# A change to a kernel

A Trainium2 kernel in Tile for eight cores. Each change is traced through the code before it is run; then its result is given, and at the end why.

## The inputs

From the reference program:

~~~python
kernel_name = 'mk_conv_seq_d2_conv_nchw256_r2_6fe9de'
~~~

The reference program's inputs, by name, type and shape, before any split over the cores:

~~~text
x: bfloat16 [8, 128, 32, 32]
L0_conv_norm_w: bfloat16 [128]
L0_conv_norm_b: bfloat16 [128]
L0_conv_wq: bfloat16 [128, 128]
L0_conv_bq: bfloat16 [128]
L0_conv_wk: bfloat16 [128, 128]
L0_conv_bk: bfloat16 [128]
L0_conv_wv: bfloat16 [128, 128]
L0_conv_bv: bfloat16 [128]
L0_conv_wp: bfloat16 [128, 128]
L0_conv_bp: bfloat16 [128]
L1_conv_w1: bfloat16 [49, 32]
L1_conv_b1: bfloat16 [32]
L1_conv_w2: bfloat16 [32, 3]
L1_conv_b2: bfloat16 [3]
L1_conv_wr: bfloat16 [128, 128]
~~~

## The kernel

This version passes the check below.

~~~python
import numpy as np
import ml_dtypes
from concourse import mybir, bass
from concourse.replica_groups import get_cc_xor_peer_info
NP = 35
NQ = 4
ROWS = 126
NB = 11
def input_shard_spec():
    return {"x": (("core_a", "core_b", "hbm"), None, None, None)}
def _spectral():
    p = np.arange(NP)
    n = np.arange(32)
    c0 = 1 / np.sqrt(32 * NP)
    ph = 2 * np.pi * (p[:, None] / NP - n[None, :] / 32)
    interior = c0 * np.cos(ph[..., None] * np.arange(-15, 16)).sum(-1)
    e = ((-1.0) ** n) / np.sqrt(32)
    ac = np.cos(2 * np.pi * 16 * p / NP) / np.sqrt(NP)
    sn = np.sin(2 * np.pi * 16 * p / NP) / np.sqrt(NP)
    at = np.vstack([interior + ac[:, None] * e[None, :], e])
    return at, np.concatenate([sn, [0.0]]), e
def _split(value, n):
    rows = np.zeros((128, n))
    left = np.float32(value)
    for k in range(3):
        rows[k] = np.float32(ml_dtypes.bfloat16(left))
        left = np.float32(left - np.float32(rows[k, 0]))
    return rows
def _consts():
    at, sn, e = _spectral()
    p = np.arange(NP)
    offs = [(i, j) for i in range(-3, 4) for j in range(-3, 4)]
    half = [(i, j) for i, j in offs if i > 0 or (i == 0 and j >= 0)]
    fi = np.array([i for i, _ in half], float)
    fj = np.array([j for _, j in half], float)
    wt = np.array([1.0 if (i, j) == (0, 0) else 2.0 for i, j in half])
    early, mid, fp, fq = {}, {}, {}, {}
    early["ident"] = np.eye(128)
    early["ones"] = np.ones((128, 128))
    early["eps6"] = _split(1e-6, 128)
    early["mean"] = np.full((128, 1), 1 / 128)
    fold = np.zeros((128, 25))
    for k, (i, j) in enumerate(half):
        fold[offs.index((i, j)), k] = 1
        fold[offs.index((-i, -j)), k] = 1
    early["fold"] = fold
    tok = np.arange(1024)
    tn, tm = tok // 32, tok % 32
    ang = 2 * np.pi * (tn[:, None] * fi[None] + tm[:, None] * fj[None]) / 32
    fe = np.concatenate([
        np.cos(ang) / 32, np.sin(ang) / 32,
        at.T[tn, :] * e[tm][:, None],
        at.T[tm, :] * e[tn][:, None],
    ], axis=1)
    mid["fe"] = fe.reshape(8, 128, 122).transpose(1, 0, 2).reshape(128, 8 * 122)
    a144 = np.zeros((128, 144))
    for j in range(4):
        a144[j * 32:(j + 1) * 32, j * 36:(j + 1) * 36] = at.T
    mid["a144"] = a144
    fwd = np.zeros((128, ROWS))
    for j in range(3):
        fwd[j * 33:j * 33 + 32, j * 36:(j + 1) * 36] = at.T
        fwd[j * 33 + 32, j * 36:(j + 1) * 36] = -sn
    mid["fwd"] = fwd
    ext = np.zeros((128, 6, ROWS))
    for k in range(6):
        j, p0 = k // 2, 18 * (k % 2)
        ext[j * 33:j * 33 + 32, k, 108:126] = at.T[:, p0:p0 + 18]
        ext[j * 33 + 32, k, 108:126] = -sn[p0:p0 + 18]
    mid["ext"] = ext.reshape(128, 6 * ROWS)
    mid["snq"] = np.tile(sn[None], (128, 1))
    fx = np.zeros((128, 1024))
    fx[0:36] = at[:, tn] * e[tm][None]
    fx[36:72] = at[:, tm] * e[tn][None]
    s2 = sn[:NP] ** 2
    cko = np.zeros((128, ROWS))
    ck = np.zeros((128, 3, 36))
    for t in range(3):
        a = 2 * np.pi * (fi[:, None] * p[None] + fj[:, None] * t) / NP
        ck[0:25, t, :NP] = np.cos(a)
        ck[25:50, t, :NP] = np.sin(a)
        ck[0:25, t, 35] = np.cos(a) @ s2
        ck[25:50, t, 35] = np.sin(a) @ s2
    cko[:, 0:108] = ck.reshape(128, 108)
    cko[100, 108:126] = 1
    mid["ck"] = cko
    a = 2 * np.pi * fi[:, None] * p[None] / NP
    ck[50:75, 0, :NP] = np.cos(a)
    ck[75:100, 0, :NP] = np.sin(a)
    for h in range(2):
        m = np.zeros((128, ROWS))
        m[:, 108:126] = ck[:, 0, 18 * h:18 * h + 18]
        mid[f"cx{h}"] = m
    total = np.zeros((128, ROWS))
    total[0:25] = wt[:, None]
    total[100:103] = _split(1e-8, ROWS)[0:3]
    mid["total"] = total
    ai = 2 * np.pi * fi[:, None] * p[None] / NP
    aj = 2 * np.pi * fj[:, None] * p[None] / NP
    s35 = sn[:NP][None]
    L = np.zeros((128, 72))
    L[0:25, 0:35], L[25:50, 0:35] = np.cos(ai) * s35, np.sin(ai) * s35
    L[0:25, 36:71], L[25:50, 36:71] = np.cos(aj) * s35, np.sin(aj) * s35
    mid["kl"] = L
    mk = np.zeros((128, 72))
    mk[0:36, 36:72] = 1
    mk[36:72, 0:36] = 1
    mid["mask"] = mk
    rk = np.zeros((128, 86))
    b = 2 * np.pi * fj[:, None] * np.concatenate([3 * np.arange(NB), [33, 34, 35]])[None] / NP
    rk[0:25, 0:14] = wt[:, None] * np.cos(b)
    rk[25:50, 0:14] = -wt[:, None] * np.sin(b)
    rk[50:75, 13] = wt * (np.cos(aj) @ s2 - 1)
    rk[75:100, 13] = -wt * (np.sin(aj) @ s2)
    rk[100, 0:4] = 1
    R = np.zeros((50, 72))
    R[0:25, 0:35], R[25:50, 0:35] = np.cos(ai) * s35, -np.sin(ai) * s35
    R[0:25, 36:71], R[25:50, 36:71] = np.cos(aj) * s35, -np.sin(aj) * s35
    rk[0:50, 14:86] = np.concatenate([wt, wt])[:, None] * R
    mid["rk"] = rk
    ee = np.zeros((108, 12, 32))
    for q in range(36):
        j = q % 3
        ee[j * 36:(j + 1) * 36, q // 3, :] = -sn[q] * np.outer(sn, e)
    ee[72:108, 11, :] += at
    inv = ee[:, :, :, None] * at[35][None, None, None, :]
    for q in range(NP):
        j = q % 3
        inv[j * 36:(j + 1) * 36, q // 3] += at[:, :, None] * at[q][None, None, :]
    inv[107, 11] = 0
    inv = inv.reshape(108, 12, 1024)
    full = np.zeros((ROWS, NB, 1024))
    full[0:108] = inv[:, 0:NB]
    for k in range(4):
        full[108:126, k] = fx[18 * k:18 * k + 18]
    for k in range(6):
        full[108:126, 4 + k] = inv[18 * k:18 * k + 18, 11]
    inv = full.reshape(ROWS, NB, NQ, 1024 // NQ).transpose(0, 2, 1, 3).reshape(ROWS, NB * 1024)
    g8 = np.zeros((128, 128))
    for g in range(16):
        g8[g * 8:(g + 1) * 8, g * 8:(g + 1) * 8] = 1 / 8
    fp["g8"] = g8
    G = np.zeros((128, 3))
    for h in range(4):
        G[h * 25:(h + 1) * 25, 0] = -0.25 * (fi ** 2 + fj ** 2)
        G[h * 25:(h + 1) * 25, 1] = 0.25 * (fj ** 2 - fi ** 2)
        G[h * 25:(h + 1) * 25, 2] = 0.25 * 2 * fi * fj
    fq["g"] = G
    fp["zero1"] = np.zeros((128, 1))
    fq["mhalf"] = np.full((128, 1), -0.5)
    fq["eps8"] = np.full((128, 1), 1e-8)
    fq["tiny"] = np.full((128, 1), 2.0 ** -100)
    return early, mid, inv, fp, fq
def _pack(d, dt):
    off, cols, o = {}, [], 0
    for k, v in d.items():
        off[k] = (o, v.shape[1])
        cols.append(v)
        o += v.shape[1]
    return np.ascontiguousarray(np.concatenate(cols, axis=1).astype(dt)), off
def kernel(tc, ins, outs):
    nc = tc.nc
    bf, f32, i32 = mybir.dt.bfloat16, mybir.dt.float32, mybir.dt.int32
    AF, OP = mybir.ActivationFunctionType, mybir.AluOpType
    AX = mybir.AxisListType.X
    ET = mybir.EngineType
    V, A, P, G = nc.vector, nc.scalar, nc.tensor, nc.gpsimd
    out = outs[0]
    S = 128 ** -0.5
    QW = 1024 // NQ
    early, mid, inv, fp, fq = _consts()
    c1, o1 = _pack(early, ml_dtypes.bfloat16)
    c2, o2 = _pack(mid, ml_dtypes.bfloat16)
    cf, of = _pack(fp, np.float32)
    cg, og = _pack(fq, np.float32)
    d1 = nc.inline_tensor(c1, name="cst1")
    d2 = nc.inline_tensor(c2, name="cst2")
    d3 = nc.inline_tensor(cf, name="cstf")
    d5 = nc.inline_tensor(cg, name="cstg")
    d4 = nc.inline_tensor(np.ascontiguousarray(inv.astype(ml_dtypes.bfloat16)), name="csti")
    with tc.sbuf_pool(name="sb", bufs=1) as sb, tc.psum_pool(name="ps", bufs=1) as ps:
        uid = [0]
        def T(shape, dt=bf, name=None):
            uid[0] += 1
            return sb.tile(shape, dt, name=f"{name or 't'}_{uid[0]}")
        high = [ps.tile([128, 512], f32, name=f"p{k}", offset=2048 * k) for k in range(4, 8)]
        bank = [ps.tile([128, 512], f32, name=f"w{k}", offset=2048 * k)[:] for k in range(4)]
        pair = []
        low = []
        def B(b, c0=0, c1=512):
            if b < 4:
                return bank[b][:, c0:c1]
            return high[b - 4][:, c0:c1]
        def Bb(b, c0=0, c1=1024):
            return B(b, c0 // 2, c1 // 2).bitcast(bf)
        x = T([128, 1024], name="x")
        xsrc = ins["x"][:, :, :, :].rearrange("b c h w -> (b c) (h w)")
        wq, wk, wv, wp, wr = (T([128, 128], name=f"w{i}") for i in range(5))
        t1 = T([128, c1.shape[1]], name="c1")
        tf = T([128, cf.shape[1]], f32, name="cf")
        tg = T([128, cg.shape[1]], f32, name="cg")
        t2 = T([128, c2.shape[1]], name="c2")
        ti = T([ROWS, NB * 1024], name="ci")
        junk = T([128, 512], name="junk")
        ma = T([1, 33], name="ma")
        w2r = T([33, 3], name="w2r")
        w2x = T([33, 4], name="w2x")
        vp = T([128, 8, 129], name="vp")
        w1 = T([49, 32], name="w1")
        kas = T([72, 4, ROWS], name="kas")
        def C(k):
            if k in o1:
                o, w = o1[k]
                return t1[:, o:o + w]
            o, w = o2[k]
            return t2[:, o:o + w]
        def F(k):
            if k in of:
                o, w = of[k]
                return tf[:, o:o + w]
            o, w = og[k]
            return tg[:, o:o + w]
        ident, ones = C("ident"), C("ones")
        def vec(eng, n, dt=bf):
            t = T([128, 1], dt, name=n)
            eng.dma_start(out=t[:], in_=ins[n][:].rearrange("(p o) -> p o", o=1))
            return t
        def warm(n, cols=512, bank=0):
            for _ in range(n):
                P.matmul(B(bank, 0, cols), junk[:, 0:128], junk[:, 0:cols], start=True, stop=True)
        def keep(n):
            for _ in range(n):
                P.matmul(B(3, 256, 512), junk[:, 0:128], junk[:, 0:256], start=False, stop=False, skip_group_check=True)
        order_all = {ET.PE, ET.Activation, ET.DVE, ET.Pool, ET.SP}
        sched = tc.manual_schedule(engines=order_all)
        sched.__enter__()
        zero = T([128, 1], f32, name="zero")
        V.memset(zero[:], 0.0)
        V.memset(junk[:], 0.0)
        A.preload_act_table_set("natural_log_exp_and_others")
        nc.sync.dma_start(out=x[:, 0:512], in_=xsrc[:, 0:512])
        A.dma_start(out=x[:, 512:1024], in_=xsrc[:, 512:1024])
        nc.sync.dma_start(out=wq[:], in_=ins["L0_conv_wq"][:, :])
        A.dma_start(out=tf[:], in_=d3[:, :])
        nc.sync.dma_start(out=t1[:], in_=d1[:, :])
        A.dma_start(out=wk[:], in_=ins["L0_conv_wk"][:, :])
        A.dma_start(out=w2r[0:32, :], in_=ins["L1_conv_w2"][:, :])
        A.dma_start(out=w2r[32:33, :], in_=ins["L1_conv_b2"][:].rearrange("(o p) -> o p", o=1))
        nw = vec(G, "L0_conv_norm_w", f32)
        nb = vec(G, "L0_conv_norm_b")
        bq = vec(G, "L0_conv_bq")
        nc.sync.dma_start(out=wp[:], in_=ins["L0_conv_wp"][:, :])
        nc.sync.dma_start(out=wv[:], in_=ins["L0_conv_wv"][:, :])
        bv = vec(nc.sync, "L0_conv_bv")
        bp = vec(nc.sync, "L0_conv_bp")
        nc.sync.dma_start(out=wr[:], in_=ins["L1_conv_wr"][:, :])
        half = T([128, 1], f32, name="half")
        G.memset(half[:], -0.5)
        G.memset(ma[:, 32:33], 1.0)
        G.memset(vp[:, :, 128:129], 1.0)
        G.dma_start(out=w1[:], in_=ins["L1_conv_w1"][:, :])
        G.dma_start(out=ma[:, 0:32], in_=ins["L1_conv_b1"][:].rearrange("(o p) -> o p", o=1))
        nc.sync.dma_start(out=tg[:], in_=d5[:, :])
        nc.sync.dma_start(out=t2[:], in_=d2[:, :])
        for k in range(NQ):
            nc.sync.dma_start(out=ti[:, NB * QW * k:NB * QW * (k + 1)], in_=d4[:, NB * QW * k:NB * QW * (k + 1)])
        st = T([128, 12], f32, name="st")
        mv = T([128, 3], f32, name="mv")
        for k in range(2):
            V.bn_stats(st[:, 6 * k:6 * k + 6], x[:, 512 * k:512 * k + 512])
        V.bn_aggr(mv[:, 0:2], st[:])
        V.scalar_tensor_tensor(mv[:, 1:2], mv[:, 0:1], mv[:, 0:1], mv[:, 1:2], OP.mult, OP.add)
        V.tensor_scalar_mul(mv[:, 2:3], mv[:, 0:1], -1.0)
        warm(7)
        wg = T([128, 128], name="wg")
        wgn = T([128, 128], name="wgn")
        xT = T([128, 8, 128], name="xT")
        def turn(j0, j1):
            for j in range(j0, j1):
                P.transpose(Bb(6, 128 * j, 128 * j + 128), x[:, 128 * j:128 * j + 128], ident)
        warm(1, bank=2)
        P.matmul(B(7, 1, 2), C("eps6")[0:3, :], ones[0:3, 0:1], start=True, stop=False, skip_group_check=True)
        P.matmul(B(7, 0, 3), F("g8"), mv[:], start=False, stop=True, skip_group_check=True)
        P.matmul(B(1, 0, 128), wq[:], wk[:], start=True, stop=True)
        A.copy(wg[:], B(1, 0, 128))
        A.activation(wgn[:], B(1, 0, 128), AF.Copy, scale=nw[:])
        turn(0, 4)
        wT = T([128, 128], name="wT")
        wpT = wT[:]
        P.transpose(Bb(4, 0, 128), wp[:], ident)
        A.copy(wpT, Bb(4, 0, 128))
        turn(4, 8)
        P.matmul(B(0, 0, 1), wg[:], nb[:], start=True, stop=False)
        P.matmul(B(0, 0, 1), wk[:], bq[:], start=False, stop=False)
        P.matmul(B(4, 256, 384), wv[:], wpT, start=True, stop=True)
        warm(4, 256, bank=2)
        veps = T([128, 1], f32, name="veps")
        V.tensor_scalar(veps[:], B(7, 0, 1), B(7, 2, 3), B(7, 1, 2), OP.mult, OP.add)
        nmean = T([128, 1], name="nmean")
        V.tensor_copy(nmean[:], B(7, 2, 3))
        rstd = T([128, 1], f32, name="rstd")
        G.tensor_tensor(rstd[:], veps[:], half[:], OP.pow)
        G.memset(kas[:], 0.0)
        kern = T([103, 1], name="kern")
        G.memset(kern[:], 1.0)
        G.tensor_copy(w2x[:, 0:3], w2r[:])
        G.tensor_scalar(w2x[:, 3:4], w2r[:, 2:3], -2.0, None, OP.mult)
        wpv = T([128, 128], name="wpv")
        A.copy(wpv[:], B(4, 256, 384))
        wpvn = T([128, 128], name="wpvn")
        A.activation(wpvn[:], B(4, 256, 384), AF.Copy, scale=nw[:])
        wga = T([128, 128], name="wga")
        V.tensor_scalar_mul(wga[:], wgn[:], rstd[:])
        ga = T([128, 1], f32, name="ga")
        V.tensor_mul(ga[:], rstd[:], nw[:])
        wpva = T([128, 128], name="wpva")
        P.matmul(B(0, 0, 1), wga[:], nmean[:], start=False, stop=True)
        P.matmul(B(2, 0, 256), wga[:], x[:, 0:256], start=True, stop=True)
        P.matmul(B(3, 0, 256), wga[:], x[:, 256:512], start=True, stop=True)
        gb = T([128, 1], name="gb")
        V.scalar_tensor_tensor(gb[:], nmean[:], ga[:], nb[:], OP.mult, OP.add)
        apb = T([128, 1], f32, name="apb")
        V.tensor_mul(apb[:], B(0, 0, 1), ga[:])
        V.tensor_scalar_mul(wpva[:], wpvn[:], rstd[:])
        h = T([128, 1024], name="h")
        V.tensor_scalar(h[:, 0:256], B(2, 0, 256), ga[:], apb[:], OP.mult, OP.add)
        A.activation(h[:, 256:512], B(3, 0, 256), AF.Identity, bias=apb[:], scale=ga[:])
        bias_bc = T([128, 128], name="bias")
        for k, (b, w) in enumerate(((gb[:], wpv[:]), (bv[:], wpT), (bp[:], ident))):
            P.matmul(B(7, 128, 256), b.to_broadcast([128, 128]), w, start=(k == 0), stop=(k == 2))
        wrT = T([128, 128], name="wrT")
        w1f = T([25, 32], name="w1f")
        P.matmul(B(7, 384, 416)[0:25, :], C("fold")[0:49, :], w1[:], start=True, stop=True)
        P.transpose(Bb(7, 896, 1024), wr[:], ident)
        V.tensor_copy(bias_bc[:], B(7, 128, 256))
        def project(k):
            for j in range(4):
                P.matmul(B((4, 5)[k], 128 * j, 128 * j + 128), x[:, 128 * (4 * k + j):128 * (4 * k + j) + 128], wpva[:],
                         start=True, stop=True)
            V.tensor_tensor(vp[:, 4 * k:4 * k + 4, 0:128], B((4, 5)[k]).rearrange("p (j c) -> p j c", j=4),
                            bias_bc[:].unsqueeze(1).to_broadcast([128, 4, 128]), OP.add)
        project(0)
        rr = T([128, 8], f32, name="rr")
        s_ = [T([128, 128], name=f"s{i}") for i in range(8)]
        E = [[T([128, 2, 512], name=f"E{ih}_{jp}") for jp in range(4)] for ih in range(2)]
        withx = (True, True, True, True, False, False, True, False)
        fe = C("fe")
        AV = ((4, 0), (4, 1), (4, 2), (5, 0), (6, 0), (6, 1), (5, 1), (4, 0))
        def av_ap(i, n=129):
            b, o = AV[i]
            return B(b, 129 * o, 129 * o + n)
        def scores_first():
            for jj in range(2):
                P.matmul(B(jj), x[:, 128 * jj:128 * jj + 128], h[:, 0:512], start=True, stop=True)
                A.activation(E[0][0][:, jj, :], B(jj), AF.Exp, bias=F("zero1"), scale=S)
        def scores(ih, jp, dg=None):
            for jj in range(2):
                j = 2 * jp + jj
                P.matmul(B(2 * (jp % 2) + jj), x[:, 128 * j:128 * j + 128], h[:, 512 * ih:512 * ih + 512],
                         start=True, stop=(dg is None))
                if dg is not None:
                    P.matmul(B(2 * (jp % 2) + jj), ones, dg[:].rearrange("p t c -> p (t c)"), start=False, stop=True)
            src = pair[jp % 2].rearrange("p (j i) -> p j i", j=2)
            for i0, i1 in ((0, 512),) if (ih, jp) != (1, 3) else ((0, 256), (256, 512)):
                A.activation(E[ih][jp][:, :, i0:i1], src[:, :, i0:i1], AF.Exp, bias=F("zero1"), scale=S)
        def values(ih, jp, ts=(0, 1, 2, 3), js=(0, 1)):
            turns = [(jj, t) for t in ts for jj in js]
            for jj, t in turns:
                i = 4 * ih + t
                first = jp == 0 and jj == 0 and i in (0, 3, 4, 7)
                P.matmul(av_ap(i), E[ih][jp][:, jj, 128 * t:128 * t + 128], vp[:, 2 * jp + jj, :],
                         start=first, stop=(jp == 3 and jj == 1), skip_group_check=True)
        def normalize(tiles):
            for i in tiles:
                if withx[i]:
                    V.scalar_tensor_tensor(s_[i][:], av_ap(i, 128), rr[:, i:i + 1], xT[:, i, :], OP.mult, OP.add)
                else:
                    A.activation(s_[i][:], av_ap(i, 128), AF.Copy, scale=rr[:, i:i + 1])
        def inverse_sums(i0, n):
            b, o = AV[i0]
            V.reciprocal(rr[:, i0:i0 + n], B(b, 129 * o, 129 * (o + n)).rearrange("p (k c) -> p k c", c=129)[:, :, 128])
        def pieces(i):
            return [s_[i][:]] + ([] if withx[i] else [xT[:, i, :]])
        def centre(tiles, last=7):
            for i in tiles:
                P.matmul(B(7, 0, 122), s_[i][:], fe[:, 122 * i:122 * i + 122], start=(i == 0), stop=(i == last))
        def centre_x():
            for k in range(8):
                if not withx[k]:
                    P.matmul(B(7, 0, 122), xT[:, k, :], fe[:, 122 * k:122 * k + 122], start=False, stop=False)
        U = [T([128, 12, 33], name=f"U{k}") for k in range(3)]
        Vt = T([99, 12, 128], name="Vt")
        xe = T([128, 72], name="xe")
        un = T([128, 1], f32, name="un")
        mag = T([128, 25], name="mag")
        sq = T([128, 50], f32, name="sq")
        m2 = T([128, 25], f32, name="m2")
        lm = T([128, 25], f32, name="lm")
        def along_w():
            for i in range(8):
                ap = B(i // 2, (i % 2) * 144, (i % 2) * 144 + 144)
                pc = pieces(i)
                for k, src in enumerate(pc):
                    P.matmul(ap, src, C("a144"), start=(i % 2 == 0 and k == 0), stop=(k == len(pc) - 1), skip_group_check=True)
        def magnitude_a():
            A.activation(sq[:], B(7, 0, 50), AF.Square, bias=F("zero1"))
            V.tensor_add(m2[:], sq[:, 0:25], sq[:, 25:50])
        def magnitude_b():
            V.tensor_copy(xe[:], B(7, 50, 122))
            V.tensor_copy(un[:], B(7, 85, 86))
            A.activation(lm[:], m2[:], AF.Ln, bias=F("tiny"))
            A.activation(mag[:], lm[:], AF.Exp, bias=F("zero1"), scale=0.5)
        scores_first()
        V.tensor_copy(w1f[:], B(7, 384, 416)[0:25, :])
        V.tensor_copy(wrT[:], Bb(7, 896, 1024))
        wrT = wrT[:]
        project(1)
        pair += [ps.tile([128, 1024], f32, name=f"pair{k}", offset=4096 * k)[:] for k in range(2)]
        bank[:] = [pair[k // 2][:, 512 * (k % 2):512 * (k % 2) + 512] for k in range(4)]
        scores(0, 1)
        values(0, 0, (0, 1, 2), (0,))
        scores(0, 2)
        values(0, 0, (0, 1, 2), (1,))
        P.matmul(B(7), wga[:], x[:, 512:1024], start=True, stop=True)
        V.tensor_scalar(h[:, 512:1024], B(7), ga[:], apb[:], OP.mult, OP.add)
        V.tensor_copy(xT[:], Bb(6).rearrange("p (j c) -> p j c", j=8))
        scores(0, 3)
        values(0, 0, (3,))
        values(0, 1)
        scores(1, 0)
        values(0, 2)
        scores(1, 1)
        values(0, 3)
        inverse_sums(0, 3)
        inverse_sums(3, 1)
        normalize((3, 0, 1, 2))
        scores(1, 2)
        values(1, 0, (0, 1))
        scores(1, 3)
        values(1, 0, (2, 3))
        values(1, 1, (0, 1))
        values(1, 2, (0, 1))
        values(1, 1, (2, 3))
        values(1, 3, (0, 1))
        inverse_sums(4, 2)
        normalize((4, 5))
        values(1, 2, (2, 3))
        values(1, 3, (2, 3))
        inverse_sums(6, 1)
        inverse_sums(7, 1)
        normalize((6, 7))
        centre((0, 1, 2, 3))
        centre_x()
        centre((4, 5, 6, 7))
        bad = T([128, 16], name="bad")
        G.tensor_scalar(bad[:, 0:8], rr[:], 1e-30, None, OP.is_lt)
        G.tensor_scalar(bad[:, 8:16], rr[:], 1e30, None, OP.is_gt)
        P.matmul(B(6, 448, 464)[0:1, :], ones[:, 0:1], bad[:], start=True, stop=True)
        flag_t = T([1, 8], i32, name="flag")
        V.tensor_reduce(flag_t[:, 0:1], B(6, 448, 464)[0:1, :], AX, OP.max)
        warm(2, 256, 5)
        magnitude_a()
        low.append(ps.tile([128, 2048], f32, name="low", offset=0))
        pair[:] = [low[0][:, 1024 * k:1024 * k + 1024] for k in range(2)]
        bank[:] = [low[0][:, 512 * k:512 * k + 512] for k in range(4)]
        cen = T([25, 1], name="cen")
        xs = T([72, 128], name="xs")
        hid = T([33, 1], name="hid")
        prv, pra = B(7, 4, 6)[0:100, :], B(5, 256, 258)[0:100, :]
        def u_evac(eng, k):
            src = low[0][:].rearrange("c (b x) -> c b x", b=4)[:, :, 0:288].rearrange("c b (n q) -> c q b n", q=36)[:, 12 * k:12 * k + 12]
            eng(U[k][:, :, 0:32].rearrange("c q (b n) -> c q b n", b=4), src)
        VB, XB, RB = (0, 5, 6), (5, 1, 2), (3, 4)
        def v_mm(k, bs=range(4)):
            for b in bs:
                P.matmul(B(VB[k], 128 * b, 128 * b + 128)[0:99, :], U[k][:, 3 * b:3 * b + 3, :].rearrange("c q n -> c (q n)"), wrT,
                         start=True, stop=True)
        def v_evac(eng, k, b=0, n=4):
            eng(Vt[:, 4 * k + b:4 * k + b + n, :].rearrange("p b c -> p (b c)"), B(VB[k], 128 * b, 128 * (b + n))[0:99, :])
        def fwd(k, start, stop):
            n = 3 if k == 2 else 4
            P.matmul(B(XB[k], 0, 128 * n)[0:ROWS, :], C("fwd")[0:99, :], Vt[:, 4 * k:4 * k + n, :].rearrange("p b c -> p (b c)"),
                     start=start, stop=stop, skip_group_check=True)
        def fwd_half(b):
            P.matmul(B(XB[1], 128 * b, 128 * b + 256)[0:ROWS, :], C("fwd")[0:99, :], Vt[:, 4 + b:6 + b, :].rearrange("p b c -> p (b c)"),
                     start=False, stop=(b == 2), skip_group_check=True)
        def fwd_ext(b, start, stop):
            k = b - 4
            P.matmul(B(XB[b // 4], 128 * (b % 4), 128 * (b % 4) + 128)[0:ROWS, :], C("ext")[0:99, ROWS * k:ROWS * k + ROWS], Vt[:, 11, :],
                     start=start, stop=stop, skip_group_check=True)
        late = [(i, k, src) for i in range(4, 8) for k, src in enumerate(pieces(i))]
        def residual(ns):
            for n in ns:
                i, k, src = late[n]
                P.matmul(B(RB[1], 128 * (i % 4), 128 * (i % 4) + 128), src, ident, start=(n == 0), stop=False,
                         skip_group_check=True)
        def residual_first():
            for i in range(4):
                P.matmul(B(RB[0], 128 * i, 128 * i + 128), s_[i][:], ident, start=(i == 0), stop=False, skip_group_check=True)
        def front():
            along_w()
            magnitude_b()
        front()
        flag = nc.values_load(flag_t[0:1, 0:1], engines=[ET.PE, ET.Activation, ET.DVE], min_val=0, max_val=2048)
        with tc.If(flag > 0):
            for ih in range(2):
                dg = T([128, 4, 128], name="dg")
                for t in range(4):
                    i0 = 512 * ih + 128 * t
                    for k in range(2):
                        P.matmul(B(2 * (t % 2) + k), h[:, i0:i0 + 128], x[:, 512 * k:512 * k + 512], start=True, stop=True)
                    m1 = T([128, 1], f32, name="m1")
                    V.tensor_reduce(m1[:], pair[t % 2], AX, OP.max, negate=True)
                    V.tensor_scalar_mul(dg[:, t, :], ident, m1[:])
                for jp in range(4):
                    scores(ih, jp, dg)
                    values(ih, jp)
                if ih == 0:
                    inverse_sums(0, 3)
                    inverse_sums(3, 1)
                else:
                    inverse_sums(4, 2)
                    inverse_sums(6, 1)
                    inverse_sums(7, 1)
                normalize(range(4 * ih, 4 * ih + 4))
                centre(range(4 * ih, 4 * ih + 4), 8)
            centre_x()
            magnitude_a()
            front()
        for k in (2, 1, 0):
            V.tensor_scalar_mul(U[k][:, :, 32], C("snq")[:, 12 * k:12 * k + 12], un[:])
        P.matmul(B(7, 2, 3)[0:33, :], ma[:], ones[0:1, 0:1], start=True, stop=False, skip_group_check=True)
        P.matmul(B(7, 0, 1)[0:25, :], mag[:], C("mean"), start=False, stop=True, skip_group_check=True)
        P.matmul(B(5, 0, 128)[0:72, :], xe[:], wrT, start=True, stop=True)
        residual((0, 1))
        u_evac(A.copy, 2)
        V.tensor_copy(cen[:], B(7, 0, 1)[0:25, :])
        V.tensor_copy(xs[:], B(5, 0, 128)[0:72, :])
        P.matmul(B(7, 2, 3)[0:32, :], w1f[:], cen[:], start=False, stop=True, skip_group_check=True)
        V.tensor_scalar_max(hid[:], B(7, 2, 3)[0:33, :], 0.0)
        v_mm(2, (0, 1))
        residual((2, 3))
        hb = hid[:].to_broadcast([33, 100])
        P.matmul(prv, hb, w2x[:, 0:2], start=False, stop=True, skip_group_check=True)
        P.matmul(pra, hb, w2x[:, 2:4], start=False, stop=True, skip_group_check=True)
        v_mm(2, (2, 3))
        u_evac(A.copy, 1)
        u_evac(A.copy, 0)
        g = F("g")[0:100, :]
        z1, e8 = F("zero1")[0:100, :], F("eps8")[0:100, :]
        pk = B(6, 0, NB)[0:ROWS, :]
        bank[:] = [ps.tile([128, 512], f32, name=f"x{k}", offset=2048 * k)[:] for k in range(4)]
        v_mm(0)
        la = T([100, 3], f32, name="la")
        A.activation(la[:, 0:2], pra, AF.Exp, bias=z1)
        A.activation(la[:, 2:3], la[:, 0:1], AF.Square, bias=e8)
        v_mm(1)
        residual((4, 5, 6))
        residual_first()
        v_evac(A.copy, 2)
        p0, p1 = prv[:, 0:1], prv[:, 1:2]
        r2 = T([100, 2], f32, name="r2")
        V.tensor_scalar(r2[:, 0:1], p0, p0, 2.0 ** -126, OP.mult, OP.max)
        p1g = T([100, 1], f32, name="p1g")
        V.tensor_scalar_add(p1g[:], p1, 2.0 ** -56)
        V.scalar_tensor_tensor(r2[:, 1:2], p1g[:], p1g[:], r2[:, 0:1], OP.mult, OP.add)
        rin = T([100, 1], f32, name="rin")
        G.tensor_tensor(rin[:], r2[:, 1:2], F("mhalf")[0:100, :], OP.pow)
        u1 = T([100, 2], f32, name="u1")
        V.tensor_mul(u1[:, 0:1], p0, g[:, 2:3])
        V.scalar_tensor_tensor(u1[:, 1:2], p1g[:], g[:, 1:2], u1[:, 0:1], OP.mult, OP.add)
        sd = T([100, 2], f32, name="sd")
        V.tensor_scalar(sd[:, 0:1], la[:, 1:2], la[:, 2:3], g[:, 0:1], OP.add, OP.mult)
        V.scalar_tensor_tensor(sd[:, 1:2], la[:, 1:2], la[:, 2:3], u1[:, 1:2], OP.subtract, OP.mult)
        v_evac(V.tensor_copy, 1, 0, 2)
        v_evac(V.tensor_copy, 1, 2, 2)
        v_evac(A.copy, 0, 0, 2)
        A.activation(kern[0:100, :], rin[:], AF.Exp, bias=sd[:, 0:1], scale=sd[:, 1:2])
        v_evac(A.copy, 0, 2, 2)
        fwd(2, True, False)
        fwd_ext(8, False, False)
        fwd_ext(9, False, True)
        for b in range(4, 8):
            fwd_ext(b, b == 4, False)
        fwd_half(0)
        rk = T([101, 86], name="rk")
        V.tensor_tensor(rk[:], C("rk")[0:101, :], kern[0:101, :].to_broadcast([101, 86]), OP.mult)
        ksum = B(7, 128, 129)[0:ROWS, :]
        P.matmul(ksum, C("total")[0:103, :], kern[:], start=True, stop=True)
        rs = T([ROWS, 1], f32, name="rs")
        V.reciprocal(rs[:], ksum)
        P.matmul(pk, C("ck")[0:101, :], rk[:, 0:NB], start=True, stop=False, skip_group_check=True)
        for h in range(2):
            P.matmul(pk[:, 4 + h:10:2], C(f"cx{h}")[0:100, :], rk[0:100, 11:14], start=False, stop=(h == 1), skip_group_check=True)
        Kf = T([ROWS, NB], f32, name="Kf")
        V.tensor_scalar_mul(Kf[:], pk, rs[:])
        pl = B(0, 0, 72)[0:72, :]
        P.matmul(pl, C("kl")[0:50, :], rk[0:50, 14:86], start=True, stop=True)
        fwd_half(2)
        V.tensor_tensor(kas[:, :, 108:126], pl.rearrange("p (b i) -> p b i", b=4),
                        C("mask")[0:72, :].rearrange("p (b i) -> p b i", b=4), OP.mult)
        fwd(0, True, False)
        Y = T([ROWS, NB, 128], name="Y")
        def apply_dve(b0, n):
            V.tensor_tensor(Y[:, b0:b0 + n, :], B(XB[b0 // 4], 128 * (b0 % 4), 128 * (b0 % 4 + n))[0:ROWS, :].rearrange("p (b c) -> p b c", b=n),
                            Kf[:, b0:b0 + n].unsqueeze(2).to_broadcast([ROWS, n, 128]), OP.mult)
        def apply_act(b):
            A.activation(Y[:, b, :], B(XB[b // 4], 128 * (b % 4), 128 * (b % 4) + 128)[0:ROWS, :], AF.Copy,
                         scale=Kf[:, b:b + 1])
        for b in (8, 9, 10):
            apply_act(b)
        apply_dve(4, 2)
        apply_dve(6, 2)
        def couple():
            for b in range(4):
                P.matmul(B(XB[0], 128 * b, 128 * b + 128)[0:ROWS, :], kas[:, b, :], xs[:], start=False, stop=(b == 3),
                         skip_group_check=True)
        y = [T([128, QW], name=f"y{k}") for k in range(NQ)]
        ev = [T([128, 8, QW], name=f"ev{k}") for k in range(NQ)]
        own = out[0, :, :, :].rearrange("c h w -> c (h w)")
        others = out[1:8, :, :, :].rearrange("b c h w -> c b (h w)")
        order = [8, 4, 5, 9, 6, 7, 10, 0, 1, 2, 3]
        turns = (0, 2, 1, 3)
        for n, k in enumerate(turns):
            c0 = QW * k
            py = B(RB[c0 // 512], c0 % 512, c0 % 512 + QW)
            for t, b in enumerate(order):
                if n == 0 and t == 0:
                    couple()
                    apply_dve(0, 2)
                    apply_dve(2, 2)
                P.matmul(py, Y[:, b, :], ti[:, NB * c0 + QW * b:NB * c0 + QW * (b + 1)], start=False, stop=(t == NB - 1),
                         skip_group_check=True)
            (A.copy if n != 1 else V.tensor_copy)(y[k][:], py)
            A.dma_start(out=own[:, c0:c0 + QW], in_=y[k][:])
        sched.__exit__(None, None, None)
        with tc.collective(replica_groups=[list(range(8))], shared_outs=[e[:] for e in ev], sems=NQ) as cc:
            for arm in tc.SwitchCoreId([ET.Pool, ET.SP]):
                r = arm.logical % 8
                if r == 0:
                    cc.wait_entry_barrier(synchronizes=[e[:] for e in ev])
                    for k in turns:
                        cc.wait_inc(cc.sems[k], 3 * 16 + 4 * 8, acquire=[ev[k][:]])
                        nc.sync.dma_start(out=others[:, :, QW * k:QW * (k + 1)], in_=ev[k][:, 1:8, :])
                else:
                    info = get_cc_xor_peer_info(arm.logical, r, node_id_4=arm.node_id_4)
                    for k in turns:
                        cc.remote_dma(ev[k][:, r, :], y[k][:], remote_sem=cc.sems[k], pid=info.peer_pid,
                                      routing_id=info.peer_routing_id, dma_engine_mask=info.peer_dma_mask)
~~~

## The check

Each version is built for the chip and then run in the instruction-level simulator with its race detector on. The run must end, and the outputs must be finite and agree with the reference within bounds. A version can fail by a data race, a semaphore race, a deadlock, NaN or inf, wrong values, a read of memory that it has not written, or a refusal by the build. The simulator fills memory that was never written with NaN and refuses most reads of bytes that still belong to an earlier tile. Tile gives a tile its slot at its first write; tiles of one tag take their slots in the order in which the code first writes them, while other ready work may be reordered; a deadlock over slots is found when the kernel is built.

## Change 1, to the kernel above

~~~diff
--- before.py
+++ after.py
@@ -458,7 +458,6 @@
         P.matmul(B(6, 448, 464)[0:1, :], ones[:, 0:1], bad[:], start=True, stop=True)
         flag_t = T([1, 8], i32, name="flag")
         V.tensor_reduce(flag_t[:, 0:1], B(6, 448, 464)[0:1, :], AX, OP.max)
-        warm(2, 256, 5)
         magnitude_a()
         low.append(ps.tile([128, 2048], f32, name="low", offset=0))
         pair[:] = [low[0][:, 1024 * k:1024 * k + 1024] for k in range(2)]
@@ -541,8 +540,8 @@
         v_mm(2, (0, 1))
         residual((2, 3))
         hb = hid[:].to_broadcast([33, 100])
-        P.matmul(prv, hb, w2x[:, 0:2], start=False, stop=True, skip_group_check=True)
-        P.matmul(pra, hb, w2x[:, 2:4], start=False, stop=True, skip_group_check=True)
+        P.matmul(prv, hb, w2x[:, 0:2], start=True, stop=True, skip_group_check=True)
+        P.matmul(pra, hb, w2x[:, 2:4], start=True, stop=True, skip_group_check=True)
         v_mm(2, (2, 3))
         u_evac(A.copy, 1)
         u_evac(A.copy, 0)
@@ -563,11 +562,11 @@
         V.tensor_scalar(r2[:, 0:1], p0, p0, 2.0 ** -126, OP.mult, OP.max)
         p1g = T([100, 1], f32, name="p1g")
         V.tensor_scalar_add(p1g[:], p1, 2.0 ** -56)
+        u1 = T([100, 2], f32, name="u1")
+        V.tensor_mul(u1[:, 0:1], p0, g[:, 2:3])
         V.scalar_tensor_tensor(r2[:, 1:2], p1g[:], p1g[:], r2[:, 0:1], OP.mult, OP.add)
         rin = T([100, 1], f32, name="rin")
         G.tensor_tensor(rin[:], r2[:, 1:2], F("mhalf")[0:100, :], OP.pow)
-        u1 = T([100, 2], f32, name="u1")
-        V.tensor_mul(u1[:, 0:1], p0, g[:, 2:3])
         V.scalar_tensor_tensor(u1[:, 1:2], p1g[:], g[:, 1:2], u1[:, 0:1], OP.mult, OP.add)
         sd = T([100, 2], f32, name="sd")
         V.tensor_scalar(sd[:, 0:1], la[:, 1:2], la[:, 2:3], g[:, 0:1], OP.add, OP.mult)
~~~

### Trace

**1. The hunks.**
- Hunk 1 deletes `warm(2, 256, 5)`: two zero matmuls into `B(5, 0, 256)` with `start=True`, just before `magnitude_a()`.
- Hunk 2 turns `start=False` into `start=True` on the `prv` matmul (bank 7, columns 4:6, partitions 0:100) and the `pra` matmul (bank 5, columns 256:258, partitions 0:100).
- Hunk 3 moves the creation of `u1` and `V.tensor_mul(u1[:, 0:1], p0, g[:, 2:3])` ahead of the second `r2` write and of `rin`.

**2. What did the deleted matmuls provide?** They wrote zeros to columns 0:256 and, by `start=True`, cleared the written-bits of all bank 5. Outside the `flag > 0` path, the columns used next are `B(5, 0, 128)[0:72]` for `xe`, which has its own `start=True`, and `pra`, which does not overlap 0:256; the later `v_mm(1)` and `fwd(0, True, False)` start their own groups. So nobody consumed the zeros. The bits are another matter. `AV[6]` is (5, 1), columns 129:258, so `values` sets the bits of columns 256 and 257 in every quadrant. The `xe` matmul has M=72 and clears quadrants 0 to 2 only, by the Trainium skill's PSUM page (bank times the quadrants written). Quadrant 3, partitions 96:100 of `pra`, would stay set. With `start=False` kept, those four rows would add to stale sums of attention tile 6.

**3. Does hunk 2 cover that?** `pra` now carries `start=True` with M=100, rounded to 128 partitions. It clears all four quadrants of bank 5 and overwrites columns 256:258. The bit dependence left by hunk 1 is closed by that flag, in the `flag > 0` path too, where `values` sets those bits again.

**4. Does the new clear in bank 5 hurt an open group?** The earlier user is `xe` into `B(5, 0, 128)[0:72]`, `start=True, stop=True`, a single matmul. Its reader is `V.tensor_copy(xs[:], B(5, 0, 128)[0:72, :])`. A clear removes bits, not data, and `xs` stands before `hid` on the Vector queue; `pra` needs `hb`, which is `hid`. Both accesses are to one tile, `high[1]`, so Tile also tracks the same-bank pair. Later users are `v_mm(1)`, each piece with `start=True`, and `fwd(0, True, False)`. `couple()` accumulates after that `fwd(0)`, not across `pra`. No partial sum spans the clear.

**5. Does the new clear in bank 7 hurt an open group?** In order:
- `ma` into `B(7, 2, 3)[0:33]`, `start=True`.
- `mag` into `B(7, 0, 1)[0:25]`, `start=False`.
- `w1f` with `cen` into `B(7, 2, 3)[0:32]`, `start=False, stop=True`.
- `hid` reads `B(7, 2, 3)[0:33]`.
- `prv`.

All three accumulations are issued and consumed before `prv`, because `hid` feeds `hb`. TensorE matmuls complete in program order. The next write to bank 7 is `ksum`, with `start=True`. Nothing adds onto bits that `prv` clears.

**6. Were the old bits under `prv` needed as set?** `prv` is meant to be a plain product of `hid` and `w2x[:, 0:2]`. The `ma` start covers 64 partitions, while `centre` set columns 0:122 on all four quadrants. By the quadrant rule, the old `start=False` in quadrants 2 and 3 leaned on a wider clear than that. The new flag overwrites on all 100 rows under either granularity, so the intended value is what is written. The old dependence goes away.

**7. Do `prv` and `pra` disturb each other?** They sit in banks 7 and 5, and a zero region is one bank. Residual sums opened by `residual((0, 1))` are in bank 4, since `RB = (3, 4)`, so `start=(n == 0)` there is untouched.

**8. Orderings that went with the deleted block.** The warm matmuls waited on the `normalize` reads of bank 5. The `xe` write now meets those reads directly: `normalize((3, 0, 1, 2))` and `normalize((6, 7))` read `high[1]`, and Tile tracks tile accesses. `s_` feeds `along_w`, ahead of `xe` on TensorE. No hand-written semaphore existed here. Neighbours on TensorE are the `bad` matmul into bank 6 and `along_w` into banks 0 to 3.

**9. Hunk 3.** `u1[:, 0:1]` reads `p0` (PSUM, one tensor input) and `g[:, 2:3]` from `tg`, with `g` assigned before. It needs nothing from `r2` or `rin`. Its reader, `u1[:, 1:2]`, comes later and still uses `g[:, 1:2]` and `p1g`. `r2[:, 1:2]` still follows `r2[:, 0:1]` and `p1g`; `rin` follows it. `u1` keeps shape [100, 2] and a unique name. `p0` is intact: bank 7 is next written by `ksum`, which needs `kern`, then `rin` and `sd`, all later. Legality and space are unchanged.

**10. Weighing.** No failing access was found. The riskiest is the `pra` clear of bank 5; `V.tensor_copy(xs[:], ...)` before `hid`, and `fwd(0, True, False)` after, close it. The forecast is a pass.

Verdict before the run: it passes the check (chance of passing: 96 in 100).

### Result

The version passed the check.

## Why change 1 passed

A near version produced NaN or inf:

~~~text
concourse.bass_interp.WorkerFailure: Worker process crashed during simulation: 1 (exit code 1), 2 (exit code 1), 3 (exit code 1), 4 (exit code 1), 5 (exit code 1), 6 (exit code 1), 7 (exit code 1), 8 (exit code 1)
Worker 1 raised bass_rust.NonfiniteError: dt.float32@p5_101_set+256:[[512, 100], [1, 2]]_acted has 8 nonfinite elements, 4%
(The other workers' errors are in this exception's `raised`, and on stderr.)
~~~

From that version to this one:

~~~diff
--- before.py
+++ after.py
@@ -541,6 +541,6 @@
         residual((2, 3))
         hb = hid[:].to_broadcast([33, 100])
-        P.matmul(prv, hb, w2x[:, 0:2], start=False, stop=True, skip_group_check=True)
-        P.matmul(pra, hb, w2x[:, 2:4], start=False, stop=True, skip_group_check=True)
+        P.matmul(prv, hb, w2x[:, 0:2], start=True, stop=True, skip_group_check=True)
+        P.matmul(pra, hb, w2x[:, 2:4], start=True, stop=True, skip_group_check=True)
         v_mm(2, (2, 3))
         u_evac(A.copy, 1)
~~~

The easiest place to break is `pra`, columns 256:258 of bank 5. `AV[6]` is (5, 1), so `values` writes columns 129:258 of bank 5 and leaves the written-bits of 256 and 257 set in all four quadrants. The deleted `warm(2, 256, 5)` had cleared them: `start=True` with M=128 clears the whole bank, and its zeros set bits again only in columns 0:256.

With it gone, the only clear before `pra` is the `xe` matmul, M=72, which rounds to partitions 0:96. That rule is in the Trainium skill's PSUM page: bank times the quadrants written.

The near version kept `start=False` on `pra`. Its message names bank 5 at +256, 100 partitions by 2 columns, with 8 nonfinite elements: 4 rows times 2 columns, 4% of 200. The rows are likely 96 to 99, where `pra` was added to the sums of attention tile 6 and the Exp into `la` overflowed. The message prints no row numbers.

Now `start=True` on `pra`, M=100, clears all four quadrants and overwrites. It hurts no open sum: `xs` is read before `hid`, which feeds `pra`, and `fwd(0, True, False)` opens a new group later. The same flag on `prv` comes after `hid` has read bank 7.

On a chip. No chip run of this version is shown, and a pass in the simulator leaves that open.

The trace in hindsight. The forecast was right. Steps 2 and 3 decided it: the four rows 96 to 99 worked out there agree with 8 elements in the near version's message.

Step 6 rested on a guess: "leaned on a wider clear than that". No printed line between the last `centre` matmul and `prv` clears quadrants 2 and 3 of bank 7, and the `ma` start covers partitions 0:64. So the old `prv` likely added to stale sums in rows 64:100, within the check's bounds; its size is not shown.

The `flag > 0` path named in step 3 runs `values` after the deleted block, so the earlier kernel had no clear of quadrant 3 between those `values` and `pra` either; that branch is not known to have run.

When a dummy matmul with `start=True` is removed from a bank, find each later `start=False` write there that should not add to old sums and check that some remaining start, issued after the last matmul of the old sums on its columns, covers all its quadrants, rounding M up to a multiple of 32.
